# Gated linear recurrence with short convolution, plus top-1 routed expert layer

A Trainium2 kernel in raw Bass, and a series of changes to it. Each change is traced through the code, then its result is given.

The kernel normalises 4096 tokens in 32 tiles shared by the Pool, scalar and vector engines, transposes them on PE for `xnT`, and stores the rows to `xn_rows`. The router's logits give each token an expert and a slot, and a one-hot matmul builds `idx_in` and `idx_out`; the Pool queue gathers rows by expert with indirect DMAs and scatters the results to `y_rows`. PE runs `turn`, `up` and `down` for eight experts, while the stage plans interleave convolution, gates, decay, recurrence and output projection between them on PE, the scalar engine and the vector engine. Buffers are reused by alias: `hs` is `xnT`, `attn` is `sca`, `ybuf` is `dec`, and `gathered` is `xn_tok`. Every order between engines comes from counted semaphores, and each batch of DMAs is awaited only at its full count.

## The inputs

The reference program's inputs, by name, type and shape:

~~~text
L0_attn_x: float32 [16, 256, 128]
L0_attn_conv_w: float32 [128, 1, 4]
L0_attn_conv_b: float32 [128]
L0_attn_W_r: float32 [128, 128]
L0_attn_b_r: float32 [128]
L0_attn_W_i: float32 [128, 128]
L0_attn_b_i: float32 [128]
L0_attn_log_a: float32 [128]
L0_attn_W_out: float32 [128, 128]
L0_attn_gamma: float32 [128]
L0_ffn_Wr: float32 [128, 8]
L0_ffn_W1: float32 [8, 128, 512]
L0_ffn_W2: float32 [8, 512, 128]
~~~

## The kernel

This version passes the check below.

~~~python
from contextlib import ExitStack
import concourse.bass as bass
from concourse import mybir
F32 = mybir.dt.float32
I32 = mybir.dt.int32
F16 = mybir.dt.float16
F32R = mybir.dt.float32r
ALU = mybir.AluOpType
ACT = mybir.ActivationFunctionType
AX_X = mybir.AxisListType.X
P = 128
B, L, D = 16, 256, 128
T = B * L
E, F = 8, 512
CAP = T // E
C = 4
TC = T // C
SC = TC // L
NH = 8
HT = T // NH
NT = T // P
KF = F // P
WW = F + KF * D
ST = CAP // P
NS = E * ST
TAPS = 4
LN_EPS = 1e-5
RMS_EPS = 1e-6
LOGA_FLOOR = -20.0
ROUND = 1.5 * 2.0 ** 30
WR_T, WI_T, WO_T = 0, D, 2 * D
ROUTER = 3 * D
CONV_W = ROUTER + E
CONV_B, BIAS_R, BIAS_I, LOG_A = (CONV_W + TAPS + i for i in range(4))
NPAR = LOG_A + 1
def rglru_moe_kernel(nc, x, params, gamma, weights, xn_rows, y_rows, out):
    x_rows = x.rearrange("b l d -> (b l) d")
    out_rows = out.rearrange("b l d -> (b l) d")
    def tile_rows(dram, t0, nt):
        return dram[t0 * P:(t0 + nt) * P, :].rearrange("(t p) d -> p t d", p=P)
    def own_rows(dram, t0, nt):
        return dram[0:T, :].rearrange("(p t) d -> p t d", t=NT)[:, t0:t0 + nt, :]
    def tiles(buf, t0, nt):
        return buf[:, t0 * D:(t0 + nt) * D].rearrange("p (t d) -> p t d", d=D)
    with ExitStack() as ctx:
        def sb(name, shape, dt=F32):
            return ctx.enter_context(nc.sbuf_tensor(name, shape, dt))
        def psum(name):
            return ctx.enter_context(nc.psum_tensor(name, [P, 512], F32))
        def sem(name):
            return ctx.enter_context(nc.semaphore(name))
        par = sb("par", [P, NPAR])
        gam = sb("gam", [P, D])
        w_raw = sb("w_raw", [P, E, WW])
        w_hi = sb("w_hi", [P, 2, F], F32R)
        w_lo = sb("w_lo", [P, 2, F], F32R)
        x_tok = sb("x_tok", [P, NT * D])
        xn_tok = sb("xn_tok", [P, NT * D])
        xnT = sb("xnT", [P, T])
        xc = sb("xc", [P, T])
        dec = sb("dec", [P, T])
        inp = sb("inp", [P, T])
        sca = sb("sca", [P, T])
        h_sb = sb("h_sb", [P, KF * CAP])
        xg_hi = sb("xg_hi", [P, CAP], F32R)
        xg_lo = sb("xg_lo", [P, CAP], F32R)
        ident = sb("ident", [P, P])
        diag = sb("diag", [P, TAPS, P])
        ones = sb("ones", [P, P], F16)
        later = sb("later", [P, P], F16)
        offset = sb("offset", [P, E * NT], F16)
        tok_id = sb("tok_id", [P, NT], F16)
        block_id = sb("block_id", [P, ST, NT], F16)
        slot_in = sb("slot_in", [P, ST])
        spare = sb("spare", [P, E, ST])
        emask = sb("emask", [P, NT, E])
        tmask = sb("tmask", [P, E, NT])
        eps = sb("eps", [P, 3])
        quarter = eps[:, 2:3]
        stats = sb("stats", [P, NT, 3])
        std = sb("std", [P, NT])
        rstd = sb("rstd", [P, NT])
        nmr = sb("nmr", [P, NT])
        half_b = sb("half_b", [P, 2])
        lna = sb("lna", [P, 8])
        top = sb("top", [P, NT])
        eq = sb("eq", [P, NT, E])
        nth = sb("nth", [P, NT, E])
        shifted = sb("shifted", [P, NT, E])
        onehot = sb("onehot", [P, E, NT], F16)
        run = sb("run", [P, E, NT], F16)
        picked = sb("picked", [P, E, NT])
        rank = sb("rank", [P, NT])
        hi16 = sb("hi16", [P, NT], F16)
        lo16 = sb("lo16", [P, NT], F16)
        in_block = sb("in_block", [P, ST, NT], F16)
        block_val = sb("block_val", [P, ST, NT], F16)
        hi_val = sb("hi_val", [P, E, ST, NT], F16)
        low_eq = sb("low_eq", [P, P, NT], F16)
        empty = sb("empty", [P, E, ST])
        dump = sb("dump", [P, E, ST])
        idx_in = sb("idx_in", [P, NS], I32)
        idx_out = sb("idx_out", [P, NS], I32)
        keep = sb("keep", [P, NT])
        prob = sb("prob", [P, NT])
        sq = sb("sq", [P, D])
        ssq = sb("ssq", [P, NT])
        rms = sb("rms", [P, NT])
        values = inp[:, T // 2:T].bitcast(F16).rearrange("p (v t) -> p v t", t=NT)
        zeros = sca[:, 0:TC]
        gathered = xn_tok
        hs = xnT
        attn = sca
        ybuf = dec
        bank = [psum(f"bank{i}") for i in range(8)]
        tp = [bank[0], bank[1]]
        conv_bank = [bank[2], bank[3]]
        gate = [bank[4], bank[5]]
        hbank = [bank[0], bank[1], bank[2]]
        xg_bank = bank[3]
        tb = bank[6]
        logits = bank[6][:, 0:NT * E]
        table = bank[6][:, 0:NS]
        before = bank[7][:, 0:E * NT]
        totals = bank[7][:, E * NT:E * NT + E]
        obank = [bank[4], bank[5], bank[7]]
        def tile_of(e, s):
            if e == E - 1 and s >= 1:
                return hbank[s - 1][:, 0:D]
            return tb[:, s * D:(s + 1) * D]
        UNITS = ((0, 4), (4, 4), (8, 8), (16, 8), (24, 8))
        NU = len(UNITS)
        x_in = [sem(f"x_in{u}") for u in range(NU)]
        par_in = sem("par_in")
        gam_in = sem("gam_in")
        w_in = [sem(f"w_in{e}") for e in range(E)]
        zeroed = sem("zeroed")
        zero_out = sem("zero_out")
        xn_out = sem("xn_out")
        eps_done = sem("eps_done")
        ident_done = sem("ident_done")
        fill = sem("fill")
        consts = sem("consts")
        masks = sem("masks")
        valued = sem("valued")
        diag_done = sem("diag_done")
        coef = sem("coef")
        lna_act = sem("lna_act")
        stat_done = sem("stat_done")
        std_done = sem("std_done")
        rstd_done = sem("rstd_done")
        nmr_done = sem("nmr_done")
        norm_dve = sem("norm_dve")
        norm_act = sem("norm_act")
        norm_pool = sem("norm_pool")
        tp_done = sem("tp_done")
        xnT_act = sem("xnT_act")
        xnT_dve = sem("xnT_dve")
        logits_done = sem("logits_done")
        route = sem("route")
        onehot_done = sem("onehot_done")
        run_done = sem("run_done")
        before_done = sem("before_done")
        shift_done = sem("shift_done")
        exp_done = sem("exp_done")
        hi_done = sem("hi_done")
        low_done = sem("low_done")
        table_done = sem("table_done")
        dump_done = sem("dump_done")
        idx_done = sem("idx_done")
        prob_done = sem("prob_done")
        conv_mm = sem("conv_mm")
        conv_act = sem("conv_act")
        conv_dve = sem("conv_dve")
        gate_mm = sem("gate_mm")
        gate_free = sem("gate_free")
        decay_done = sem("decay_done")
        square_done = sem("square_done")
        clip_done = sem("clip_done")
        scale_done = sem("scale_done")
        gated_done = sem("gated_done")
        input_done = sem("input_done")
        scan_done = sem("scan_done")
        o_mm = sem("o_mm")
        ssq_done = sem("ssq_done")
        rms_std = sem("rms_std")
        rms_done = sem("rms_done")
        attn_done = sem("attn_done")
        sum_done = sem("sum_done")
        gather_in = [sem(f"gather_in{e}") for e in range(E)]
        w_hi_done = sem("w_hi_done")
        w_lo_done = sem("w_lo_done")
        xg_tp = sem("xg_tp")
        xg_done = sem("xg_done")
        xg_lo_done = sem("xg_lo_done")
        h_mm = sem("h_mm")
        h_done = sem("h_done")
        y_mm = sem("y_mm")
        y_done = sem("y_done")
        scattered = sem("scattered")
        y_in = [sem(f"y_in{n}") for n in range(NH)]
        weighed = sem("weighed")
        final_done = sem("final_done")
        stored = sem("stored")
        block = ctx.enter_context(nc.Block())
        POOL_TILES = (2, 3, 6, 7, 10, 11, 14, 15, 18, 19, 23, 26, 27, 31)
        ACT_TILES = (0, 1, 4, 5, 8, 9, 13, 16, 17, 22, 25)
        DVE_TILES = (12, 20, 21, 24, 28, 29, 30)
        DVE_HALVES = (7,)
        PE_CONV = 3
        def normalised(eng, n):
            for done, mine in ((norm_dve, DVE_TILES), (norm_act, ACT_TILES), (norm_pool, POOL_TILES)):
                count = sum(t < 4 * (n + 1) for t in mine)
                if count:
                    eng.wait_ge(done, count)
        def transposed(eng, n):
            if n in DVE_HALVES:
                eng.wait_ge(xnT_dve, sum(m <= n for m in DVE_HALVES))
            else:
                eng.wait_ge(xnT_act, n + 1 - sum(m <= n for m in DVE_HALVES))
        def convolved(eng, n):
            if n < PE_CONV:
                eng.wait_ge(conv_act, n + 1)
            else:
                eng.wait_ge(conv_dve, TAPS * (1 + (n - PE_CONV + 1) // 2))
        PE_AFTER_TABLE = "gates0"
        PE_AT = {5: "project0", 7: "project6 project7"}
        PE_AFTER = {0: "gates1", 1: "gates2", 2: "gates3", 5: "project1 project2", 6: "project3 project4 project5"}
        ACT_AT = {0: "decay0", 1: "decay1", 2: "decay2", 3: "decay3", 4: "scale1 scale2 scale3",
                  6: "squares1 squares2", 7: "squares3 squares4 squares5 squares6 squares7"}
        ACT_AFTER = {0: "gates1", 1: "gates2", 2: "gates3", 3: "scale0", 5: "squares0"}
        DVE_AT = {4: "recur0", 6: "rows0"}
        DVE_LATE = {0: "taps3", 1: "gated0 clip0", 2: "gated1 clip1", 3: "gated2 clip2 gated3 clip3",
                    4: "recur1", 5: "recur2 recur3", 6: "rows1 rows2", 7: "rows3 rows4 rows5 rows6 rows7"}
        DVE_AFTER = {}
        def stages(plan, e, names):
            for word in plan.get(e, "").split():
                stage = word.rstrip("0123456789")
                names[stage](int(word[len(stage):]))
        @block.sync
        def _(sp):
            for u, (t0, nt) in enumerate(UNITS):
                sp.dma_start(tiles(x_tok, t0, nt), tile_rows(x_rows, t0, nt)).then_inc(x_in[u], 16)
            for e in range(2):
                sp.dma_start(w_raw[:, e, :], weights[:, e * WW:(e + 1) * WW]).then_inc(w_in[e], 16)
            for u, (t0, nt) in enumerate(UNITS):
                normalised(sp, (t0 + nt) // 4 - 1)
                sp.dma_start(own_rows(xn_rows, t0, nt), tiles(xn_tok, t0, nt)).then_inc(xn_out, 16)
            sp.wait_ge(zeroed, 1)
            for c in range(C):
                sp.dma_start(y_rows[c * TC:(c + 1) * TC, :].rearrange("(p j) d -> p (j d)", p=P),
                             zeros).then_inc(zero_out, 16)
            for e in range(2, E):
                sp.dma_start(w_raw[:, e, :], weights[:, e * WW:(e + 1) * WW]).then_inc(w_in[e], 16)
            sp.wait_ge(scattered, 16 * NS)
            for n in range(NH):
                sp.dma_start(tiles(ybuf, 4 * n, 4), own_rows(y_rows, 4 * n, 4)).then_inc(y_in[n], 16)
            for n in range(0, NH, 2):
                sp.wait_ge(final_done, n + 1)
                sp.dma_start(tile_rows(out_rows, 4 * n, 4), tiles(ybuf, 4 * n, 4)).then_inc(stored, 16)
            sp.wait_ge(stored, 16 * NH)
        @block.gpsimd
        def _(pool):
            g = nc.gpsimd
            exact = dict(allow_small_or_imprecise_dtypes=True)
            g.memset(eps[:, 0:1], LN_EPS).then_inc(eps_done, 1)
            g.memset(eps[:, 1:2], RMS_EPS).then_inc(eps_done, 1)
            g.memset(eps[:, 2:3], 0.25).then_inc(eps_done, 1)
            g.memset(ident[:, :], 0.0).then_inc(fill, 1)
            g.memset(ones[:, :], 1.0).then_inc(fill, 1)
            g.memset(later[:, :], 0.0).then_inc(fill, 1)
            pool.wait_ge(fill, 1)
            g.affine_select(out=ident[:, :], in_=ident[:, :], compare_op=ALU.not_equal, fill=1.0, base=0,
                            pattern=[[-1, P]], channel_multiplier=1).then_inc(ident_done, 1)
            pool.wait_ge(fill, 3)
            g.affine_select(out=later[:, :], in_=later[:, :], compare_op=ALU.is_ge, fill=-1.0, base=0,
                            pattern=[[1, P]], channel_multiplier=-1).then_inc(consts, 1)
            g.iota(tok_id[:, :], [[1, NT]], base=-T // 2, channel_multiplier=NT, **exact).then_inc(consts, 1)
            g.iota(block_id[:, :, :], [[P, ST], [0, NT]], base=0, channel_multiplier=0, **exact).then_inc(consts, 1)
            g.iota(slot_in[:, :], [[P, ST]], base=0, channel_multiplier=1, **exact).then_inc(consts, 1)
            g.iota(spare[:, :, :], [[CAP, E], [P, ST]], base=T // 2, channel_multiplier=1,
                   **exact).then_inc(consts, 1)
            def normalise(u):
                t0, nt = UNITS[u]
                pool.wait_ge(nmr_done, u + 1)
                for t in range(t0, t0 + nt):
                    if t in POOL_TILES:
                        g.tensor_scalar(xn_tok[:, t * D:(t + 1) * D], x_tok[:, t * D:(t + 1) * D], rstd[:, t:t + 1],
                                        nmr[:, t:t + 1], ALU.mult, ALU.add).then_inc(norm_pool, 1)
            def number(part):
                v0, v1 = part * P // 4, (part + 1) * P // 4
                g.iota(values[:, v0:v1, :], [[1, P // 4], [0, NT]], base=v0, channel_multiplier=0,
                       **exact).then_inc(valued, 1)
            number(0)
            normalise(0)
            number(1)
            normalise(1)
            pool.wait_ge(par_in, 16)
            pool.wait_ge(ident_done, 1)
            for k in range(TAPS):
                g.tensor_scalar(diag[:, k, :], ident[:, :], par[:, CONV_W + k:CONV_W + k + 1], 0.0, ALU.mult,
                                ALU.add).then_inc(diag_done, 1)
            normalise(2)
            normalise(3)
            normalise(4)
            number(2)
            number(3)
            def gather(e):
                for s in range(e * ST, (e + 1) * ST):
                    g.indirect_dma_start(gathered[:, s * D:(s + 1) * D], None, xn_rows,
                                         bass.IndirectOffsetOnAxis(ap=idx_in[:, s:s + 1], axis=0)
                                         ).then_inc(gather_in[e], 16)
            def scatter(e):
                for s in range(e * ST, (e + 1) * ST):
                    pool.wait_ge(y_done, s + 1 if e == E - 1 else ST * (e + 1))
                    g.indirect_dma_start(y_rows, bass.IndirectOffsetOnAxis(ap=idx_out[:, s:s + 1], axis=0),
                                         gathered[:, s * D:(s + 1) * D], None).then_inc(scattered, 16)
            pool.wait_ge(xn_out, 16 * NU)
            pool.wait_ge(tp_done, NH)
            pool.wait_ge(idx_done, 1)
            AHEAD = 4
            for e in range(AHEAD):
                gather(e)
            pool.wait_ge(idx_done, 2)
            pool.wait_ge(zero_out, 16 * C)
            for e in range(E):
                scatter(e)
                if e + AHEAD < E:
                    gather(e + AHEAD)
        @block.tensor
        def _(pe):
            mm = nc.tensor.matmul
            pe.wait_ge(ident_done, 1)
            for _ in range(24):
                mm(bank[7][:, 0:P], ident[:, :], ident[:, :], start=True, stop=True)
            def router(n):
                if n == 0:
                    pe.wait_ge(par_in, 16)
                transposed(pe, n)
                for t in range(4 * n, 4 * n + 4):
                    last = mm(logits[:, t * E:(t + 1) * E], xnT[:, t * P:(t + 1) * P],
                              par[:, ROUTER:ROUTER + E], start=True, stop=True)
                last.then_inc(logits_done, 1)
            for n in range(NH):
                normalised(pe, n)
                if n >= 2:
                    transposed(pe, n - 2)
                for i in range(4):
                    t = 4 * n + i
                    last = nc.tensor.transpose(tp[n % 2][:, i * P:(i + 1) * P],
                                               xn_tok[:, t * D:(t + 1) * D], ident[:, :])
                last.then_inc(tp_done, 1)
                if n >= 1:
                    router(n - 1)
            router(NH - 1)
            def conv(n, first, last_tap):
                if n == 0 and first == 0:
                    pe.wait_ge(diag_done, TAPS)
                elif n >= 2 and first == 0:
                    pe.wait_ge(conv_act, n - 1)
                cols = slice(n * HT, (n + 1) * HT)
                bnk = conv_bank[n % 2][:, :]
                src = xnT[:, cols].rearrange("d (s l) -> d s l", l=L)
                dst = bnk.rearrange("d (s l) -> d s l", l=L)
                for back in range(first, last_tap):
                    if back == 0:
                        ins = mm(bnk, diag[:, TAPS - 1, :], xnT[:, cols], start=True, stop=False)
                    else:
                        ins = mm(dst[:, :, back:], diag[:, TAPS - 1 - back, :], src[:, :, 0:L - back],
                                 start=False, stop=(back == TAPS - 1))
                if last_tap == TAPS:
                    ins.then_inc(conv_mm, 1)
            def gate_half(c, i):
                n = 4 * c + i
                convolved(pe, 2 * c + i % 2)
                if n >= 2:
                    pe.wait_ge(gate_free, n - 1)
                w = WR_T if i < 2 else WI_T
                mm(gate[n % 2][:, :], par[:, w:w + D], xc[:, c * TC + (i % 2) * HT:c * TC + (i % 2 + 1) * HT],
                   start=True, stop=True).then_inc(gate_mm, 1)
            def gates(c):
                for i in range(4):
                    gate_half(c, i)
            conv(0, 0, 2)
            pe.wait_ge(masks, 3)
            pe.wait_ge(consts, 5)
            mm(before, ones[:, :], offset[:, :], start=True, stop=False)
            pe.wait_ge(onehot_done, 1)
            mm(before, later[:, :], onehot[:, :, :].rearrange("p e t -> p (e t)"), start=False, stop=False)
            pe.wait_ge(run_done, 1)
            mm(before, ones[:, :], run[:, :, :].rearrange("p e t -> p (e t)"), start=False,
               stop=True).then_inc(before_done, 1)
            mm(totals, ones[:, :], run[:, :, NT - 1], start=True, stop=True).then_inc(before_done, 1)
            conv(0, 2, TAPS)
            conv(1, 0, 2)
            pe.wait_ge(shift_done, 1)
            pe.wait_ge(hi_done, 1)
            for t in range(NT):
                if t % (NT // 4) == 0:
                    pe.wait_ge(low_done, t // (NT // 4) + 1)
                last = mm(table, low_eq[:, :, t], hi_val[:, :, :, t].rearrange("p e s -> p (e s)"),
                          start=(t == 0), stop=(t == NT - 1))
            last.then_inc(table_done, 1)
            conv(1, 2, TAPS)
            conv(2, 0, TAPS)
            def turn(e):
                pe.wait_ge(gather_in[e], 16 * ST)
                if e == 0:
                    pe.wait_ge(conv_act, PE_CONV)
                else:
                    pe.wait_ge(xg_lo_done, e)
                for i in range(ST):
                    s = e * ST + i
                    last = nc.tensor.transpose(xg_bank[:, i * P:(i + 1) * P],
                                               gathered[:, s * D:(s + 1) * D], ident[:, :])
                last.then_inc(xg_tp, 1)
            def up(e):
                pe.wait_ge(xg_lo_done, e + 1)
                pe.wait_ge(w_lo_done, e + 1)
                for k in range(KF):
                    n = e * KF + k
                    if n >= 3:
                        pe.wait_ge(h_done, n - 2)
                    b = hbank[n % 3][:, :]
                    w = slice(k * P, (k + 1) * P)
                    mm(b, w_hi[:, e % 2, w], xg_hi[:, :], start=True, stop=False)
                    mm(b, w_hi[:, e % 2, w], xg_lo[:, :], start=False, stop=False)
                    mm(b, w_lo[:, e % 2, w], xg_hi[:, :], start=False, stop=True).then_inc(h_mm, 1)
            def down(e):
                if e == 0:
                    pe.wait_ge(idx_done, 2)
                else:
                    pe.wait_ge(y_done, ST * e)
                for s in range(ST):
                    for k in range(KF):
                        if s == 0:
                            pe.wait_ge(h_done, KF * e + k + 1)
                        last = mm(tile_of(e, s), h_sb[:, k * CAP + s * P:k * CAP + (s + 1) * P],
                                  w_raw[:, e, F + k * D:F + (k + 1) * D], start=(k == 0), stop=(k == KF - 1))
                    if s == ST - 1 or e == E - 1:
                        last.then_inc(y_mm, 1)
            def project(n):
                pe.wait_ge(scan_done, n // 2 + 1)
                if n >= 3:
                    pe.wait_ge(attn_done, 4 * (n - 2))
                else:
                    pe.wait_ge(gate_free, 4 * C)
                    pe.wait_ge(dump_done, 1)
                for i in range(4):
                    t = 4 * n + i
                    last = mm(obank[n % 3][:, i * D:(i + 1) * D], hs[:, t * P:(t + 1) * P],
                              par[:, WO_T:WO_T + D], start=True, stop=True)
                last.then_inc(o_mm, 1)
            names = {"gates": gates, "project": project}
            stages({0: PE_AFTER_TABLE}, 0, names)
            turn(0)
            up(0)
            for e in range(E):
                if e + 1 < E:
                    turn(e + 1)
                down(e)
                stages(PE_AT, e, names)
                if e + 1 < E:
                    up(e + 1)
                stages(PE_AFTER, e, names)
        @block.scalar
        def _(act):
            a = nc.scalar.activation
            act.dma_start(par[:, :], params).then_inc(par_in, 16)
            act.dma_start(gam[:, :], gamma.partition_broadcast(P)).then_inc(gam_in, 16)
            nc.scalar.preload_act_table_set("sqrt_and_others")
            def root(u):
                t0, nt = UNITS[u]
                if u == 0:
                    act.wait_ge(eps_done, 3)
                act.wait_ge(stat_done, (t0 + nt) // 2)
                a(std[:, t0:t0 + nt], stats[:, t0:t0 + nt, 2], ACT.Sqrt, bias=eps[:, 0:1],
                  scale=1.0 / D).then_inc(std_done, 1)
            def normalise(u):
                t0, nt = UNITS[u]
                act.wait_ge(nmr_done, u + 1)
                for t in range(t0, t0 + nt):
                    if t in ACT_TILES:
                        a(xn_tok[:, t * D:(t + 1) * D], x_tok[:, t * D:(t + 1) * D], ACT.Identity,
                          scale=rstd[:, t:t + 1], bias=nmr[:, t:t + 1]).then_inc(norm_act, 1)
            def untile(n):
                act.wait_ge(tp_done, n + 1)
                a(xnT[:, n * HT:(n + 1) * HT], tp[n % 2][:, :], ACT.Copy).then_inc(xnT_act, 1)
            root(0)
            root(1)
            normalise(0)
            normalise(1)
            untile(0)
            root(2)
            untile(1)
            normalise(2)
            root(3)
            untile(2)
            normalise(3)
            root(4)
            untile(3)
            normalise(4)
            untile(4)
            untile(5)
            untile(6)
            nc.scalar.preload_act_table_set("natural_log_exp_and_others")
            act.wait_ge(coef, 1)
            a(lna[:, 1:2], lna[:, 0:1], ACT.Exp, scale=-1.0).then_inc(lna_act, 1)
            act.wait_ge(shift_done, 1)
            a(shifted[:, :, :], shifted[:, :, :], ACT.Exp).then_inc(exp_done, 1)
            def biased(n):
                act.wait_ge(conv_mm, n + 1)
                a(xc[:, n * HT:(n + 1) * HT], conv_bank[n % 2][:, :], ACT.Identity,
                  bias=par[:, CONV_B:CONV_B + 1]).then_inc(conv_act, 1)
            def gates(c):
                if c == 0:
                    act.wait_ge(coef, 4)
                for i, (dst, bias) in enumerate(((dec, 0), (dec, 0), (inp, 1), (inp, 1))):
                    n = 4 * c + i
                    act.wait_ge(gate_mm, n + 1)
                    if c == 2 and i == 2:
                        act.wait_ge(low_done, 4)
                    o = c * TC + (i % 2) * HT
                    a(dst[:, o:o + HT], gate[n % 2][:, :], ACT.Tanh, bias=half_b[:, bias:bias + 1],
                      scale=0.5).then_inc(gate_free, 1)
            def decay(c):
                cols = slice(c * TC, (c + 1) * TC)
                if c == 0:
                    act.wait_ge(coef, 6)
                    act.wait_ge(zero_out, 16 * C)
                act.wait_ge(gate_free, 4 * c + 2)
                a(dec[:, cols], dec[:, cols], ACT.Exp, bias=lna[:, 5:6], scale=lna[:, 5:6]).then_inc(decay_done, 1)
                act.wait_ge(decay_done, c + 1)
                a(sca[:, cols], dec[:, cols], ACT.Square).then_inc(square_done, 1)
            def lead(e):
                act.wait_ge(w_in[e], 16)
                if e >= 2:
                    act.wait_ge(h_mm, KF * (e - 1))
                a(w_hi[:, e % 2, :], w_raw[:, e, 0:F], ACT.Copy).then_inc(w_hi_done, 1)
            def columns(e):
                act.wait_ge(xg_tp, e + 1)
                a(xg_hi[:, :], xg_bank[:, :], ACT.Copy).then_inc(xg_done, 1)
            def relu(e):
                for k in range(KF):
                    n = e * KF + k
                    act.wait_ge(h_mm, n + 1)
                    a(h_sb[:, k * CAP:(k + 1) * CAP], hbank[n % 3][:, :], ACT.Relu).then_inc(h_done, 1)
            def scale(c):
                cols = slice(c * TC, (c + 1) * TC)
                act.wait_ge(clip_done, c + 1)
                a(sca[:, cols], sca[:, cols], ACT.Sqrt, bias=quarter).then_inc(scale_done, 1)
            def squares(n):
                act.wait_ge(o_mm, n + 1)
                for i in range(4):
                    t = 4 * n + i
                    if t >= 1:
                        act.wait_ge(ssq_done, t)
                    a(sq[:, :], obank[n % 3][:, i * D:(i + 1) * D], ACT.Square,
                      accum_out=ssq[:, t:t + 1]).then_inc(ssq_done, 1)
                act.wait_ge(ssq_done, 4 * (n + 1))
                a(rms[:, 4 * n:4 * n + 4], ssq[:, 4 * n:4 * n + 4], ACT.Sqrt, bias=eps[:, 1:2],
                  scale=1.0 / D).then_inc(rms_std, 1)
            biased(0)
            lead(0)
            lead(1)
            act.wait_ge(coef, 5)
            a(lna[:, 4:5], lna[:, 3:4], ACT.Ln).then_inc(lna_act, 1)
            nc.scalar.preload_act_table_set("exp_and_others")
            biased(1)
            biased(2)
            gates(0)
            columns(0)
            relu(0)
            names = {"gates": gates, "decay": decay, "scale": scale, "squares": squares}
            for e in range(E):
                if e + 1 < E:
                    columns(e + 1)
                stages(ACT_AT, e, names)
                if e + 1 < E:
                    relu(e + 1)
                if e + 2 < E:
                    lead(e + 2)
                stages(ACT_AFTER, e, names)
            def weigh(n):
                act.wait_ge(y_in[n], 16)
                for t in range(4 * n, 4 * n + 4):
                    a(ybuf[:, t * D:(t + 1) * D], ybuf[:, t * D:(t + 1) * D], ACT.Copy,
                      scale=prob[:, t:t + 1]).then_inc(weighed, 1)
            def store(n):
                act.wait_ge(final_done, n + 1)
                act.dma_start(tile_rows(out_rows, 4 * n, 4), tiles(ybuf, 4 * n, 4)).then_inc(stored, 16)
            act.wait_ge(prob_done, 1)
            weigh(1)
            weigh(3)
            store(1)
            weigh(5)
            store(3)
            weigh(7)
            store(5)
            store(7)
        @block.vector
        def _(dve):
            v = nc.vector
            v.memset(emask[:, :, :], 1.0).then_inc(masks, 1)
            v.memset(tmask[:, :, :], 1.0).then_inc(masks, 1)
            v.memset(offset[:, :], -(P / 2 + 0.5) / P).then_inc(masks, 1)
            v.memset(zeros, 0.0).then_inc(zeroed, 1)
            dve.wait_ge(masks, 2)
            v.memset(emask[:, :, 0:1], 0.0).then_inc(masks, 1)
            v.memset(tmask[:, :, 0:1], 0.0).then_inc(masks, 1)
            log_a = par[:, LOG_A:LOG_A + 1]
            def moments(u):
                t0, nt = UNITS[u]
                dve.wait_ge(x_in[u], 16)
                for t in range(t0, t0 + nt, 2):
                    v.bn_stats(stats[:, t:t + 2, :].rearrange("p t c -> p (t c)"),
                               x_tok[:, t * D:(t + 2) * D].rearrange("p (j d) -> p d j", j=2)
                               ).then_inc(stat_done, 1)
            def inverse(u):
                t0, nt = UNITS[u]
                cols = slice(t0, t0 + nt)
                dve.wait_ge(std_done, u + 1)
                v.reciprocal(rstd[:, cols], std[:, cols]).then_inc(rstd_done, 1)
                dve.wait_ge(rstd_done, u + 1)
                v.scalar_tensor_tensor(nmr[:, cols], stats[:, cols, 1], -1.0, rstd[:, cols], ALU.mult,
                                       ALU.mult).then_inc(nmr_done, 1)
            def normalise(u):
                t0, nt = UNITS[u]
                for t in range(t0, t0 + nt):
                    if t in DVE_TILES:
                        v.tensor_scalar(xn_tok[:, t * D:(t + 1) * D], x_tok[:, t * D:(t + 1) * D], stats[:, t, 1:2],
                                        rstd[:, t:t + 1], ALU.subtract, ALU.mult).then_inc(norm_dve, 1)
            def untile(n):
                dve.wait_ge(tp_done, n + 1)
                v.tensor_copy(xnT[:, n * HT:(n + 1) * HT], tp[n % 2][:, :]).then_inc(xnT_dve, 1)
            moments(0)
            moments(1)
            inverse(0)
            moments(2)
            inverse(1)
            moments(3)
            inverse(2)
            normalise(2)
            moments(4)
            inverse(3)
            normalise(3)
            inverse(4)
            normalise(4)
            dve.wait_ge(par_in, 16)
            v.tensor_scalar(lna[:, 0:1], log_a, LOGA_FLOOR, None, ALU.max).then_inc(coef, 1)
            v.tensor_scalar(lna[:, 6:7], log_a, -LOGA_FLOOR, 0.0, ALU.add, ALU.min).then_inc(coef, 1)
            v.tensor_scalar(half_b[:, :], par[:, BIAS_R:BIAS_I + 1], 0.5, None, ALU.mult).then_inc(coef, 1)
            untile(7)
            results = [0]
            def put(ins):
                results[0] += 1
                ins.then_inc(route, 1)
                return results[0]
            def need(n):
                dve.wait_ge(route, n)
            def per_token(ap):
                return ap.unsqueeze(2).to_broadcast([P, NT, E])
            lg = logits.rearrange("p (t e) -> p t e", e=E)
            dve.wait_ge(logits_done, NH)
            need(put(v.tensor_reduce(top[:, :], lg, AX_X, ALU.max)))
            need(put(v.tensor_tensor(eq[:, :, :], lg, per_token(top[:, :]), ALU.is_equal)))
            dve.wait_ge(masks, 5)
            need(put(v.tensor_tensor_scan(nth[:, :, :].rearrange("p t e -> p (t e)"),
                                          emask[:, :, :].rearrange("p t e -> p (t e)"),
                                          eq[:, :, :].rearrange("p t e -> p (t e)"), 0.0, ALU.mult, ALU.add)))
            v.scalar_tensor_tensor(onehot[:, :, :].rearrange("p e t -> p t e"), nth[:, :, :], 1.0, eq[:, :, :],
                                   ALU.is_equal, ALU.mult).then_inc(onehot_done, 1)
            dve.wait_ge(onehot_done, 1)
            v.tensor_tensor_scan(run[:, :, :].rearrange("p e t -> p (e t)"),
                                 tmask[:, :, :].rearrange("p e t -> p (e t)"),
                                 onehot[:, :, :].rearrange("p e t -> p (e t)"), 0.0, ALU.mult,
                                 ALU.add).then_inc(run_done, 1)
            v.tensor_tensor(shifted[:, :, :], lg, per_token(top[:, :]), ALU.subtract).then_inc(shift_done, 1)
            dve.wait_ge(before_done, 2)
            need(put(v.tensor_tensor(picked[:, :, :].rearrange("p e t -> p (e t)"), before,
                                     onehot[:, :, :].rearrange("p e t -> p (e t)"), ALU.mult)))
            need(put(v.tensor_reduce(rank[:, :], picked[:, :, :].rearrange("p e t -> p t e"), AX_X, ALU.add)))
            need(put(v.tensor_scalar(hi16[:, :], rank[:, :], ROUND, -ROUND, ALU.add, ALU.add)))
            low = put(v.scalar_tensor_tensor(lo16[:, :], rank[:, :], P / 2 - 0.5, hi16[:, :], ALU.add, ALU.subtract))
            def over(ap, n):
                return ap.unsqueeze(1).to_broadcast([P, n, NT])
            dve.wait_ge(consts, 5)
            need(put(v.tensor_tensor(in_block[:, :, :], block_id[:, :, :], over(hi16[:, :], ST), ALU.is_equal)))
            need(put(v.tensor_tensor(block_val[:, :, :], in_block[:, :, :], over(tok_id[:, :], ST), ALU.mult)))
            v.tensor_tensor(hi_val[:, :, :, :], onehot[:, :, :].unsqueeze(2).to_broadcast([P, E, ST, NT]),
                            block_val[:, :, :].unsqueeze(1).to_broadcast([P, E, ST, NT]), ALU.mult
                            ).then_inc(hi_done, 1)
            dve.wait_ge(valued, 4)
            need(low)
            for q in range(4):
                t = slice(q * NT // 4, (q + 1) * NT // 4)
                v.tensor_tensor(low_eq[:, :, t], values[:, :, t],
                                lo16[:, t].unsqueeze(1).to_broadcast([P, P, NT // 4]),
                                ALU.is_equal).then_inc(low_done, 1)
            need(put(v.tensor_tensor(empty[:, :, :], slot_in[:, :].unsqueeze(1).to_broadcast([P, E, ST]),
                                     totals.unsqueeze(2).to_broadcast([P, E, ST]), ALU.is_ge)))
            need(put(v.tensor_tensor(dump[:, :, :], empty[:, :, :], spare[:, :, :], ALU.mult)))
            v.tensor_scalar(dump[:, :, :], dump[:, :, :], float(T // 2), None, ALU.add).then_inc(dump_done, 1)
            dve.wait_ge(dump_done, 1)
            dve.wait_ge(table_done, 1)
            v.tensor_scalar(idx_in[:, :], table, float(T // 2), None, ALU.add).then_inc(idx_done, 1)
            v.tensor_tensor(idx_out[:, :], table, dump[:, :, :].rearrange("p e s -> p (e s)"),
                            ALU.add).then_inc(idx_done, 1)
            dve.wait_ge(lna_act, 1)
            v.tensor_scalar(lna[:, 2:3], lna[:, 1:2], 1.0, None, ALU.add).then_inc(coef, 1)
            dve.wait_ge(coef, 4)
            v.reciprocal(lna[:, 3:4], lna[:, 2:3]).then_inc(coef, 1)
            def weights_rest(e):
                dve.wait_ge(w_hi_done, e + 1)
                v.tensor_tensor(w_lo[:, e % 2, :], w_raw[:, e, 0:F], w_hi[:, e % 2, :].bitcast(F32),
                                ALU.subtract).then_inc(w_lo_done, 1)
            weights_rest(0)
            kept = put(v.tensor_scalar(keep[:, :], hi16[:, :], float(CAP), None, ALU.is_lt))
            dve.wait_ge(exp_done, 1)
            need(put(v.tensor_reduce(top[:, :], shifted[:, :, :], AX_X, ALU.add)))
            need(put(v.reciprocal(prob[:, :], top[:, :])))
            need(kept)
            v.tensor_tensor(prob[:, :], prob[:, :], keep[:, :], ALU.mult).then_inc(prob_done, 1)
            dve.wait_ge(lna_act, 2)
            v.tensor_scalar(lna[:, 5:6], lna[:, 4:5], lna[:, 6:7], 4.0, ALU.add, ALU.mult).then_inc(coef, 1)
            taps = [0]
            def convolve(first, last):
                cols = slice(first * HT, last * HT)
                src = xnT[:, cols].rearrange("d (s l) -> d s l", l=L)
                dst = xc[:, cols].rearrange("d (s l) -> d s l", l=L)
                for back in range(TAPS):
                    k = CONV_W + TAPS - 1 - back
                    if back == 0:
                        ins = v.tensor_scalar(xc[:, cols], xnT[:, cols], par[:, k:k + 1],
                                              par[:, CONV_B:CONV_B + 1], ALU.mult, ALU.add)
                    else:
                        dve.wait_ge(conv_dve, taps[0])
                        ins = v.scalar_tensor_tensor(dst[:, :, back:], src[:, :, 0:L - back], par[:, k:k + 1],
                                                     dst[:, :, back:], ALU.mult, ALU.add)
                    ins.then_inc(conv_dve, 1)
                    taps[0] += 1
            def columns_rest(e):
                dve.wait_ge(xg_done, e + 1)
                v.tensor_tensor(xg_lo[:, :], xg_bank[:, :], xg_hi[:, :].bitcast(F32),
                                ALU.subtract).then_inc(xg_lo_done, 1)
            def clip(c):
                cols = slice(c * TC, (c + 1) * TC)
                dve.wait_ge(square_done, c + 1)
                v.tensor_scalar(sca[:, cols], sca[:, cols], 1.0, -0.25, ALU.min, ALU.mult).then_inc(clip_done, 1)
            def gated(c):
                cols = slice(c * TC, (c + 1) * TC)
                dve.wait_ge(gate_free, 4 * c + 4)
                convolved(dve, 2 * c)
                convolved(dve, 2 * c + 1)
                v.scalar_tensor_tensor(inp[:, cols], inp[:, cols], 1.0, xc[:, cols], ALU.add,
                                       ALU.mult).then_inc(gated_done, 1)
            def recur(c):
                cols = slice(c * TC, (c + 1) * TC)
                dve.wait_ge(scale_done, c + 1)
                dve.wait_ge(gated_done, c + 1)
                v.tensor_tensor(inp[:, cols], inp[:, cols], sca[:, cols], ALU.mult).then_inc(input_done, 1)
                dve.wait_ge(input_done, c + 1)
                for s in range(SC):
                    o = c * TC + s * L
                    last = v.tensor_tensor_scan(hs[:, o:o + L], dec[:, o:o + L], inp[:, o:o + L], 0.0,
                                                ALU.mult, ALU.add)
                last.then_inc(scan_done, 1)
            def evict(e):
                if e < E - 1:
                    dve.wait_ge(y_mm, e + 1)
                    v.tensor_copy(gathered[:, e * ST * D:(e + 1) * ST * D], tb[:, :]).then_inc(y_done, ST)
                    return
                for s in range(ST):
                    dve.wait_ge(y_mm, e + 1 + s)
                    t = e * ST + s
                    v.tensor_copy(gathered[:, t * D:(t + 1) * D], tile_of(e, s)).then_inc(y_done, 1)
            def rows(n):
                dve.wait_ge(rms_std, n + 1)
                if n == 0:
                    dve.wait_ge(gam_in, 16)
                v.reciprocal(rms[:, 4 * n:4 * n + 4], rms[:, 4 * n:4 * n + 4]).then_inc(rms_done, 1)
                dve.wait_ge(rms_done, n + 1)
                for i in range(4):
                    t = 4 * n + i
                    v.scalar_tensor_tensor(attn[:, t * D:(t + 1) * D], obank[n % 3][:, i * D:(i + 1) * D],
                                           rms[:, t:t + 1], gam[:, :], ALU.mult, ALU.mult).then_inc(attn_done, 1)
                dve.wait_ge(attn_done, 4 * (n + 1))
                cols = slice(4 * n * D, 4 * (n + 1) * D)
                v.tensor_tensor(x_tok[:, cols], x_tok[:, cols], attn[:, cols], ALU.add).then_inc(sum_done, 1)
            def taps_of_chunk(c):
                convolve(2 * c, 2 * c + 2)
            names = {"gated": gated, "clip": clip, "recur": recur, "rows": rows, "taps": taps_of_chunk}
            convolve(3, 4)
            weights_rest(1)
            taps_of_chunk(2)
            columns_rest(0)
            for e in range(E):
                if e + 1 < E:
                    columns_rest(e + 1)
                stages(DVE_AT, e, names)
                evict(e)
                stages(DVE_LATE, e, names)
                if e + 2 < E:
                    weights_rest(e + 2)
                stages(DVE_AFTER, e, names)
            dve.wait_ge(prob_done, 1)
            for n in range(NH):
                dve.wait_ge(y_in[n], 16)
                dve.wait_ge(sum_done, n + 1)
                if n % 2 == 0:
                    for t in range(4 * n, 4 * n + 4):
                        cols = slice(t * D, (t + 1) * D)
                        last = v.scalar_tensor_tensor(ybuf[:, cols], ybuf[:, cols], prob[:, t:t + 1], x_tok[:, cols],
                                                      ALU.mult, ALU.add)
                else:
                    cols = slice(n * HT, (n + 1) * HT)
                    dve.wait_ge(weighed, 4 * (n // 2 + 1))
                    last = v.tensor_tensor(ybuf[:, cols], ybuf[:, cols], x_tok[:, cols], ALU.add)
                last.then_inc(final_done, 1)
def kernel(**inputs):
    import numpy as _np
    import concourse.bacc as _bacc
    from concourse.bass_utils import run_bass_kernel_spmd as _run
    a = {k[3:]: _np.ascontiguousarray(v) for k, v in inputs.items()}
    params = _np.concatenate([
        a["attn_W_r"].T, a["attn_W_i"].T, a["attn_W_out"].T, a["ffn_Wr"],
        a["attn_conv_w"].reshape(D, TAPS), a["attn_conv_b"].reshape(D, 1), a["attn_b_r"].reshape(D, 1),
        a["attn_b_i"].reshape(D, 1), a["attn_log_a"].reshape(D, 1)], axis=1)
    arrays = {
        "in_x": a["attn_x"],
        "in_params": _np.ascontiguousarray(params),
        "in_gamma": a["attn_gamma"],
        "in_weights": _np.ascontiguousarray(_np.concatenate([
            a["ffn_W1"].transpose(1, 0, 2),
            a["ffn_W2"].reshape(E, KF, P, D).transpose(2, 0, 1, 3).reshape(P, E, KF * D)], axis=2).reshape(P, E * WW)),
    }
    nc = _bacc.Bacc("TRN2", target_bir_lowering=False, num_devices=1)
    args = [nc.dram_tensor(n, v.shape, mybir.dt.from_np(v.dtype), kind="ExternalInput").ap()
            for n, v in arrays.items()]
    xn_rows = nc.dram_tensor("xn_rows", (T, D), F32, kind="Internal").ap()
    y_rows = nc.dram_tensor("y_rows", (2 * T, D), F32, kind="Internal").ap()
    out = nc.dram_tensor("out_0", (B, L, D), F32, kind="ExternalOutput").ap()
    rglru_moe_kernel(nc, *args, xn_rows, y_rows, out)
    r = _run(nc, [arrays], core_ids=[0])
    return r.results[0]["out_0"]
~~~

## The check

Each version is built for the chip and then run in the instruction-level simulator with its race detector on. The run must end, and the outputs must be finite and agree with the reference within bounds. A version can fail by a data race (a PSUM bank conflict among them), a semaphore race, a deadlock, NaN or inf, wrong values, a read of memory that it has not written, or a refusal by the build. The simulator fills memory that was never written with NaN and refuses most reads of bytes that still belong to an earlier tile.

## Change 1, to the kernel above

~~~diff
--- before.py
+++ after.py
@@ -307,6 +307,10 @@
             number(3)
             def gather(e):
                 for s in range(e * ST, (e + 1) * ST):
+                    if s % ST >= 2:
+                        pool.wait_ge(gather_in[e], 16 * (s % ST - 1))
+                    elif s >= 2:
+                        pool.wait_ge(gather_in[e - 1], 16 * (ST - 1 + s % ST))
                     g.indirect_dma_start(gathered[:, s * D:(s + 1) * D], None, xn_rows,
                                          bass.IndirectOffsetOnAxis(ap=idx_in[:, s:s + 1], axis=0)
                                          ).then_inc(gather_in[e], 16)
~~~

The change makes gather(e) wait, from the third slot on, on a count of gather_in[e] or gather_in[e - 1] before each indirect DMA. Two things are to be checked: whether no count awaited on gather_in[e - 1] exceeds what the gathers already issued add, and whether each count awaited below 16 * ST identifies which gathers have landed while another that increments the same semaphore is in flight.

For e >= 1 the first two slots wait on `gather_in[e - 1]`: `16 * (ST - 1 + s % ST)` is 48 for the first and 64 for the second. `gather(e - 1)` always precedes `gather(e)` on the Pool queue and issues four DMAs of 16, which is 64. No count awaited there exceeds what has been issued.

In `gather(0)`, slots 0 and 1 meet neither branch, because `elif s >= 2:` is false for both. Their DMAs leave back to back, each adding 16 to `gather_in[0]`. Slot 2 then asks `16 * (s % ST - 1)`, which is 16, with 32 increments outstanding. The Trainium skill's page "DMA: Bandwidth & Descriptors" says that the engines of a DMA finish independently and that only a full count tells what has landed. Either gather, or part of each, can bring the count to 16, so the wait has two possible producers: a semaphore race. On a chip nothing would be lost, since each gather fills its own columns of `gathered` and `turn(e)` waits for `16 * ST`.

Verdict: it fails with a semaphore race.

Result: the version failed with a semaphore race.

~~~text
SemaphoreRace: Pool (I-166) waits for semaphore $168 gather_in0 >= 16, which can be met by Pool (I-160) (incremented it to 16) and also by Pool (I-163) (incremented it to 32): on hardware the wait may pass after either.
~~~

## Change 2, to the kernel above

~~~diff
--- before.py
+++ after.py
@@ -313,6 +313,8 @@
             def scatter(e):
                 for s in range(e * ST, (e + 1) * ST):
                     pool.wait_ge(y_done, s + 1 if e == E - 1 else ST * (e + 1))
+                    if s >= 2:
+                        pool.wait_ge(scattered, 16 * (s - 1))
                     g.indirect_dma_start(y_rows, bass.IndirectOffsetOnAxis(ap=idx_out[:, s:s + 1], axis=0),
                                          gathered[:, s * D:(s + 1) * D], None).then_inc(scattered, 16)
             pool.wait_ge(xn_out, 16 * NU)
@@ -324,8 +326,10 @@
             pool.wait_ge(idx_done, 2)
             pool.wait_ge(zero_out, 16 * C)
             for e in range(E):
+                pool.wait_ge(gather_in[min(e + AHEAD, E) - 1], 16 * ST)
                 scatter(e)
                 if e + AHEAD < E:
+                    pool.wait_ge(scattered, 16 * ST * (e + 1))
                     gather(e + AHEAD)
         @block.tensor
         def _(pe):
~~~

The change paces scatter(e) by counts of scattered, and adds waits for whole experts on gather_in before each scatter(e) and on scattered before each later gather. Two things are to be checked: whether the count 16 * (s - 1) fixes which scatters have landed when two are in flight, and whether the whole-expert waits close no cycle with y_done, turn and down.

At e = 0 the Pool queue first waits for `gather_in[3]` to reach 64, which settles a batch of gathers and leaves `scattered` at 0. Scatters 0 and 1 then go out after the same `y_done` count of 4, with no wait on `scattered` between them. At s = 2 the queue asks `scattered` for `16 * (s - 1)`, which is 16, while two scatters worth 32 are in flight. The Trainium skill's page "DMA: Bandwidth & Descriptors" warns that a later DMA's early engine completions can fill an earlier one's count on a shared semaphore. The 16 may come from scatter 0 or from scatter 1, so the wait is a semaphore race before the first whole-expert wait on `scattered` is reached.

Those whole-expert waits close no cycle. Before `scatter(e)` the gathers up to expert min(e + 3, 7) are issued, so `turn(e + 1)` and `down(e)` can run and `evict(e)` can raise `y_done` to 4 * (e + 1). The wait for `16 * ST * (e + 1)` is the full count of scatters issued. On a chip the early pass would harm no data, because the slots are disjoint.

Verdict: it fails with a semaphore race.

Result: the version failed with a semaphore race.

~~~text
SemaphoreRace: Pool (I-220) waits for semaphore $185 scattered >= 16, which can be met by Pool (I-212) (incremented it to 16) and also by Pool (I-216) (incremented it to 32): on hardware the wait may pass after either.
~~~

## Change 3, to the kernel above

~~~diff
--- before.py
+++ after.py
@@ -107,6 +107,7 @@
         ssq = sb("ssq", [P, NT])
         rms = sb("rms", [P, NT])
         values = inp[:, T // 2:T].bitcast(F16).rearrange("p (v t) -> p v t", t=NT)
+        pad = sb("pad", [P, 512])
         zeros = sca[:, 0:TC]
         gathered = xn_tok
         hs = xnT
@@ -198,6 +199,7 @@
         y_mm = sem("y_mm")
         y_done = sem("y_done")
         scattered = sem("scattered")
+        paused = sem("paused")
         y_in = [sem(f"y_in{n}") for n in range(NH)]
         weighed = sem("weighed")
         final_done = sem("final_done")
@@ -224,14 +226,14 @@
             else:
                 eng.wait_ge(conv_dve, TAPS * (1 + (n - PE_CONV + 1) // 2))
         PE_AFTER_TABLE = "gates0"
-        PE_AT = {5: "project0", 7: "project6 project7"}
-        PE_AFTER = {0: "gates1", 1: "gates2", 2: "gates3", 5: "project1 project2", 6: "project3 project4 project5"}
-        ACT_AT = {0: "decay0", 1: "decay1", 2: "decay2", 3: "decay3", 4: "scale1 scale2 scale3",
-                  6: "squares1 squares2", 7: "squares3 squares4 squares5 squares6 squares7"}
-        ACT_AFTER = {0: "gates1", 1: "gates2", 2: "gates3", 3: "scale0", 5: "squares0"}
-        DVE_AT = {4: "recur0", 6: "rows0"}
-        DVE_LATE = {0: "taps3", 1: "gated0 clip0", 2: "gated1 clip1", 3: "gated2 clip2 gated3 clip3",
-                    4: "recur1", 5: "recur2 recur3", 6: "rows1 rows2", 7: "rows3 rows4 rows5 rows6 rows7"}
+        PE_AT = {0: "gates1", 1: "gates3", 4: "project0", 5: "project2", 6: "project4", 7: "project6 project7"}
+        PE_AFTER = {0: "gates2", 4: "project1", 5: "project3", 6: "project5"}
+        ACT_AT = {0: "decay0 gates1", 1: "gates3", 2: "decay3", 3: "scale1", 7: "squares6 squares7"}
+        ACT_AFTER = {0: "gates2 decay1", 1: "decay2", 2: "scale0", 3: "scale2 scale3", 4: "squares0 squares1",
+                     5: "squares2 squares3", 6: "squares4 squares5"}
+        DVE_AT = {0: "gated0 clip0", 1: "gated1", 2: "gated3 clip2"}
+        DVE_LATE = {1: "clip1 gated2", 2: "clip3", 3: "recur0 recur1", 4: "recur2 recur3", 5: "rows0 rows1",
+                    6: "rows2 rows3 rows4", 7: "rows5 rows6 rows7"}
         DVE_AFTER = {}
         def stages(plan, e, names):
             for word in plan.get(e, "").split():
@@ -318,15 +320,23 @@
             pool.wait_ge(xn_out, 16 * NU)
             pool.wait_ge(tp_done, NH)
             pool.wait_ge(idx_done, 1)
+            pauses = [0]
+            def pause():
+                g.memset(pad[:, :], 0.0).then_inc(paused, 1)
+                pauses[0] += 1
+                pool.wait_ge(paused, pauses[0])
             AHEAD = 4
             for e in range(AHEAD):
                 gather(e)
+                pause()
             pool.wait_ge(idx_done, 2)
             pool.wait_ge(zero_out, 16 * C)
             for e in range(E):
                 scatter(e)
+                pause()
                 if e + AHEAD < E:
                     gather(e + AHEAD)
+                    pause()
         @block.tensor
         def _(pe):
             mm = nc.tensor.matmul
@@ -789,11 +799,12 @@
                 v.tensor_tensor(x_tok[:, cols], x_tok[:, cols], attn[:, cols], ALU.add).then_inc(sum_done, 1)
             def taps_of_chunk(c):
                 convolve(2 * c, 2 * c + 2)
-            names = {"gated": gated, "clip": clip, "recur": recur, "rows": rows, "taps": taps_of_chunk}
+            names = {"gated": gated, "clip": clip, "recur": recur, "rows": rows}
             convolve(3, 4)
             weights_rest(1)
             taps_of_chunk(2)
             columns_rest(0)
+            taps_of_chunk(3)
             for e in range(E):
                 if e + 1 < E:
                     columns_rest(e + 1)
~~~

The change rearranges the stage plans of PE, ACT and DVE, runs taps_of_chunk(3) before the expert loop, and adds a Pool memset of pad with a wait on paused after each gather and scatter. Two things are to be checked: whether every wait in the new orders is met without a cycle across engines, and whether recur and rows overwrite xnT and sca only after their last readers.

PE and ACT meet `gates1`, `gates2` and `gates3` in one order, and `gates3` asks `conv_dve` for 12; `convolve(3, 4)`, `taps_of_chunk(2)` and `taps_of_chunk(3)` add 4 each ahead of the vector loop. Later waits look back: `clip3` in DVE_LATE[2] needs `decay3` of ACT_AT[2], `recur3` in DVE_LATE[4] needs `scale3` of ACT_AFTER[3], and `project0` in PE_AT[4] needs `recur0` of DVE_LATE[3]. Among the tightest, `project3` in PE_AFTER[5] wants `attn_done` 4 from `rows0`, which needs `squares0` of ACT_AFTER[4] and, through `evict(5)`, `down(5)`; both precede it. `project4` to `project7` want `rows1` to `rows4`, which stand in DVE_LATE[5] and DVE_LATE[6] behind `squares1` to `squares4`, fed by `project1` to `project4`. The count on `paused` is raised by Pool's own memset, so it adds no cross-engine edge.

`recur(c)` overwrites `xnT` through `hs`. The vector engine has already waited for `logits_done` 8, and `gated(c)` waited for both convolved halves, so router and taps have finished reading. `rows` overwrites `sca` through `attn`; its last reader is the multiply in `recur`, closed by `dve.wait_ge(input_done, c + 1)`, and all four `recur` precede `rows0`.

Verdict: it passes the check.

Result: the version passed the check.
